# A change to a kernel

A Trainium2 kernel in raw Bass. Each change is traced through the code before it is run; then its result is given, and at the end why.

## The inputs

From the reference program:

~~~python
kernel_name = 'mk_perceiver_d2_seqx_r8_e2c65c'
~~~

The reference program's inputs, by name, type and shape:

~~~text
x: float32 [4, 128, 128]
ctx_1024: float32 [4, 2048, 128]
L0_xattn_Wq: float32 [128, 128]
L0_xattn_bq: float32 [128]
L0_xattn_Wk: float32 [128, 128]
L0_xattn_bk: float32 [128]
L0_xattn_Wv: float32 [128, 128]
L0_xattn_bv: float32 [128]
L0_xattn_Wo: float32 [128, 128]
L0_xattn_bo: float32 [128]
L0_attn_W_in: float32 [128, 512]
L0_attn_conv_w: float32 [256, 1, 4]
L0_attn_conv_b: float32 [256]
L0_attn_W_x: float32 [256, 40]
L0_attn_W_dt: float32 [8, 256]
L0_attn_b_dt: float32 [256]
L0_attn_A_log: float32 [256, 16]
L0_attn_D: float32 [256]
L0_attn_W_out: float32 [256, 128]
L0_ffn_w_gate: float32 [512, 128]
L0_ffn_w_up: float32 [512, 128]
L0_ffn_w_down: float32 [128, 512]
L1_xattn_Wg: float32 [128, 128]
L1_xattn_bg: float32 [128]
L1_xattn_Wo: float32 [128, 128]
L1_xattn_bo: float32 [128]
L1_attn_w_qkv: float32 [384, 128]
L1_attn_w_proj: float32 [128, 128]
L1_attn_b_proj: float32 [128]
L1_attn_rel_bias_table: float32 [32, 16]
L1_ffn_W1: float32 [512, 128]
L1_ffn_b1: float32 [512]
L1_ffn_W2: float32 [128, 512]
L1_ffn_b2: float32 [128]
~~~

## The kernel

This version passes the check below. Parts that the changes do not touch are left out, as marked.

~~~python
from contextlib import ExitStack
import concourse.bass as bass
from concourse import mybir
ALU = mybir.AluOpType
ACT = mybir.ActivationFunctionType
F32 = mybir.dt.float32
BF16 = mybir.dt.bfloat16
AX = mybir.AxisListType.X
P = 128
NB = 4
D = 128
T = NB * P
NH, HD = 16, 8
HG = 4
NG = NH // HG
KEYS = 2048
NC = KEYS // P
# ... lines 18 to 21 left out
INNER = 512
IC = INNER // P
NDA = 4
# ... lines 25 to 31 stand in the diff
BC = 2 * NS
DBC = 3 * BC + DTR
EARLY = [("x", T), ("ident", P), ("wqT", D), ("wkT", D), ("wvT", D), ("woT", D), ("head_rows", D)]
COLS = [("bq", 1), ("bk", 1), ("bv", 1), ("head_mask", HG), ("conv_w", DH * CONV), ("conv_b", DH), ("b_dt", DH), ("d_skip", DH),
# ... lines 36 to 40 left out
def places(fields):
    at, out = 0, {}
    for name, width in fields:
        out[name] = (at, at + width)
        at += width
    return out, at
def two_layers(nc, early, cols, late, rows, ctx_T, ctx, out):
    st = ExitStack()
    with st:
        def sb(name, shape, dt=F32):
            return st.enter_context(nc.sbuf_tensor(name, shape, dt))
# ... lines 52 to 68 left out
        ident = E("ident")
        ctx_T_sb = sb("ctx_T_sb", [P, NB, NC, P])
# ... lines 71 to 74 left out
        X = [E("x").rearrange("p (b d) -> p b d", b=NB)]
        X += [sb(f"x{i}", [P, NB, D])[:, :, :] for i in range(1, 7)]
        xb = sb("xb", [P, NB, D])
        stats = sb("stats", [P, NB, 6])
        mv = sb("mv", [P, NB, 2])
        lnv = sb("lnv", [P, NB])
        rstd = sb("rstd", [P, NB])
        xn = sb("xn", [P, NB, D])
        xn_T = sb("xn_T", [P, T])
        ones = sb("ones", [P, P])
        eps_col = sb("eps_col", [P, 1])
        round_col = sb("round_col", [P, 1])
        ident_b = sb("ident_b", [P, P], BF16)
        one_hot_b = sb("one_hot_b", [P, BC], BF16)
        v_T = sb("v_T", [P, P])
# ... lines 90 to 96 stand in the diff
        inv_T = sb("inv_T", [NH, P])
        o_T = sb("o_T", [P, P])
        attn_T = sb("attn_T", [P, 2, P])
        region = sb("region", [P, REGION])
        used = {}
        def turn(branch, shape, dt=F32, at=None):
            size = 1
            for n in shape:
                size *= n
            words = size if dt == F32 else size // 2
            at = used.get(branch, 0) if at is None else at
            used[branch] = at + words
            assert used[branch] <= REGION, (branch, used[branch])
            flat = region[:, at:at + words]
            if dt != F32:
                flat = flat.bitcast(dt)
            if len(shape) == 1:
                return flat
            names = "abcdef"[:len(shape)]
            return flat.rearrange(f"p ({' '.join(names)}) -> p {' '.join(names)}", **dict(zip(names, shape)))
        decay = turn("ssm", [NDA, T])
        xi = turn("ssm", [DH, NB, CONV - 1 + P])
        wz = turn("heads", [2, HG, NG, HG, HD], at=used["ssm"])
        u = turn("ssm", [DH, T])
        gate = turn("ssm", [DH, T])
        bc_parts = sb("bc_parts", [3 * BC, T], BF16)
        delta = turn("ssm", [DH, T])
        du = turn("ssm", [DH, T])
        a_neg = sb("a_neg", [P, DH, NS])
        loop_at = used["ssm"]
        conv = turn("ssm", [DH, 2, T])
        sp = turn("ssm", [DH, 3, T])
        bc_rest = turn("ssm", [T])
        dt_low = turn("ssm", [T])
        state = turn("ssm", [3, T], at=loop_at)
        c_sb = turn("ssm", [2, T])
        read = turn("ssm", [3, T])
        y1 = turn("ssm", [DH, T])
        y2 = turn("ssm", [DH, T])
# ... lines 136 to 139 left out
        q_heads = turn("heads", [HG, T], at=loop_at + 1024)
        probs_T = turn("heads", [2 * NG, HG, P])
# ... lines 142 to 151 left out
        q_rnd = turn("swiglu", [NB, D])
        xq = sb("xq", [P, NB, D], BF16)
        xq_T = sb("xq_T", [P, T], BF16)
        sw = turn("swiglu", [2, INNER])
        hid = turn("swiglu", [2, INNER])
        h_abs = sb("h_abs", [P, NB])
        h_step = sb("h_step", [P, NB])
        h_inv = sb("h_inv", [P, NB])
        h_mul = sb("h_mul", [P, NB])
        h_out = sb("h_out", [P, NB])
# ... lines 162 to 168 stand in the diff
        top_c = sb("top_c", [P, NB])
        shift = sb("shift", [P, NB])
        part_sum = sb("part_sum", [P, NB, 4])
        sums = sb("sums", [P, NB])
        inv = sb("inv", [P, NB])
        p2 = turn("gated", [2, 4, 512])
        p2_T = turn("gated", [2, 4, P])
        mix_T = turn("gated", [2, P])
        g_T = turn("gated", [T])
        rel_bias = turn("gated", [NH, P])
# ... lines 179 to 183 left out
        t1 = turn("mlp", [NB, D])
        t2 = turn("mlp", [NB, D])
        h_T = turn("mlp", [IC, T])
        h_ext = sb("h_ext", [P, 2, IC])
        h_r1 = turn("mlp", [IC, T])
# ... lines 189 to 201 stand in the diff
            g_ps g_sb g_scores c_gate_ps c_gate row_max shift p2 p2T p2T_sb mix mix_sb fin
            ext ext_ps ext_diag rng zs xq8 xq8T xq8T_sb hid_ps hid_sb h_round h_q down8""".split()
        S = {n: sem("s_" + n) for n in names}
        ctx_T_in = [sem(f"s_ctx_T_in{b}") for b in range(NB)]
        ctx_in = [sem(f"s_ctx_in{b}") for b in range(NB)]
        def done(ins, name):
            return ins.then_inc(S[name], 1)
        block = st.enter_context(nc.Block())
        @block.sync
        def _(sp_):
            sp_.dma_start(early_sb[:, :], early).then_inc(S["early_in"], 16)
# ... lines 213 to 215 left out
            for b in range(2):
                sp_.dma_start(ctx_T_sb[:, b, :, :], ctx_T[b]).then_inc(ctx_T_in[b], 16)
            sp_.dma_start(late_sb[:, :], late).then_inc(S["late_in"], 16)
            for b in range(2, NB):
                sp_.dma_start(ctx_T_sb[:, b, :, :], ctx_T[b]).then_inc(ctx_T_in[b], 16)
# ... lines 221 to 226 left out
            sp_.wait_ge(S["x_ready"], 2 * NB)
            by_query = bass.AP(bias_dram, P - 1, [[REL + 1, P], [P * (REL + 2), NH], [1, P]])
            sp_.dma_start(rel_bias[:, :, :], by_query).then_inc(S["bias_in"], 16)
            for b in range(NB):
                sp_.wait_ge(S["x_ready"], 5 * NB + b + 1)
                sp_.dma_start(out[b], X[6][:, b, :]).then_inc(S["stored"], 16)
            sp_.wait_ge(S["stored"], 16 * NB)
        @block.gpsimd
        def _(pool):
            steps = [0]
            def link(ins):
                done(ins, "pool_step")
                steps[0] += 1
                pool.wait_ge(S["pool_step"], steps[0])
            done(pool.memset(ones[:, :], 1.0), "ones_set")
            done(pool.memset(k_groups[:, :, :].rearrange("p g k -> p (g k)"), 0.0), "pads")
            link(pool.memset(wz[:, :, :, :, :, :].rearrange("p i j g k d -> p (i j g k d)"), 0.0))
# ... lines 244 to 246 left out
            def add_bias(i, name, n):
                pool.wait_ge(S["rows_in"], 16)
                if i:
                    pool.wait_ge(S["x_ready"], NB * i)
                else:
                    pool.wait_ge(S["early_in"], 16)
                done(pool.tensor_tensor(xb[:, :, :], X[i], row(name)[:, None, :].to_broadcast([P, NB, D]), ALU.add),
                     "xb_ready")
            pool.wait_ge(S["early_in"], 16)
            for i, name in enumerate(("wkT", "wvT")):
                for j in range(HG):
                    done(pool.tensor_copy(wz[:, i, j, :, j, :],
                                          E(name).rearrange("p (g k d) -> p g k d", g=NG, k=HG)[:, :, j, :]), "wz")
# ... lines 260 to 262 left out
            for i, name in enumerate(w_names):
                top_q = 1.0 if i < 3 else 127.0
                link(pool.tensor_scalar(w_tmp[:, 0, :], L(name), w_inv[:, i:i + 1], ROUND, ALU.mult, ALU.add))
                link(pool.tensor_scalar(w_tmp[:, 1, :], w_tmp[:, 0, :], -ROUND, top_q, ALU.add, ALU.min))
                done(pool.tensor_scalar(wq[i][:, :], w_tmp[:, 1, :], -top_q, None, ALU.max), "w_quant")
            for k in range(NS * DH):
# ... lines 269 to 273 left out
                done(pool.tensor_tensor(read[:, k % 3, :], state[:, k % 3, :], c_sb[:, n % 2, :], ALU.mult), "read")
# ... lines 275 to 278 left out
        def _(act):
            steps = [0]
            def link(ins):
# ... lines 282 to 294 stand in the diff
                for g in range(NG):
                    rows = slice(32 * g, 32 * g + 32)
                    ins = act.activation(k_groups[rows, g, v * P:v * P + P], bank[6][rows, 0:P], ACT.Identity,
                                         bias=C("bk")[rows, :])
# ... lines 299 to 305 stand in the diff
                        act.wait_ge(S["neg_max"], w + 1)
                        if w >= 3:
# ... lines 308 to 343 stand in the diff
                done(act.activation(xi[:, hf, :, CONV - 1:], bank[hf][:, :].rearrange("p (b t) -> p b t", b=NB),
                                    ACT.Copy), "xi_sb")
            act.wait_ge(S["res_ps"], DH)
            for hf in range(DH):
                done(act.activation(gate[:, hf, :], bank[2 + hf][:, :], ACT.Silu), "gate_sb")
            for hf in range(DH):
                act.wait_ge(S["conv"], hf + 1)
                done(act.activation(u[:, hf, :], conv[:, hf, 1, :], ACT.Silu, bias=C("conv_b", hf)), "u")
            act.preload_act_table_set("natural_log_exp_and_others")
            act.wait_ge(S["dbc_ps"], 1)
            done(act.activation(dt_low[96:96 + DTR, :], bank[6][96:96 + DTR, :], ACT.Copy), "dt_sb")
            done(act.activation(bc_parts[:, :], bank[6][0:3 * BC, :], ACT.Copy), "bc_hi")
            for hf in range(DH):
                act.wait_ge(S["dt_ps"], hf + 1)
                done(act.activation(sp[:, hf, 0, :], bank[4 + hf][:, :], ACT.Identity, bias=C("b_dt", hf)), "sp_z")
                act.wait_ge(S["sp_z"], hf + 1)
                link(act.activation(sp[:, hf, 1, :], sp[:, hf, 0, :], ACT.Abs))
                link(act.activation(sp[:, hf, 2, :], sp[:, hf, 1, :], ACT.Exp, scale=-1.0))
                done(act.activation(sp[:, hf, 1, :], sp[:, hf, 2, :], ACT.Ln, bias=1.0), "sp_exp")
            act.wait_ge(S["delta"], DH)
            act.wait_ge(S["a_neg"], 1)
            for k in range(NS * DH):
                n, hf = k // DH, k % DH
                if hf == 0:
# ... lines 368 to 370 left out
                    done(act.activation(c_sb[:, n % 2, :], bank[2 + n % 2][:, :], ACT.Copy), "c_sb")
                if k >= NDA:
                    act.wait_ge(S["state"], k - NDA + 1)
# ... lines 374 to 380 stand in the diff
            act.wait_ge(S["q_gate"], 1)
            for b in range(NB + 1):
                if b < NB:
# ... lines 384 to 386 left out
                    done(act.activation(sw[:, b % 2, :], bank[1 + b % 2][:, :], ACT.Silu, scale=q_gate[:, b:b + 1]),
                         "silu")
                if b >= 1:
                    c = b - 1
                    act.wait_ge(S["hqT"], c + 1)
                    if c >= 2:
                        act.wait_ge(S["down"], c - 1)
# ... lines 394 to 401 stand in the diff
                act.wait_ge(S["shift"], b + 1)
                for g in range(4):
                    if b >= 2:
                        act.wait_ge(S["p2T"], 4 * (b - 2) + g + 1)
                    done(act.activation(p2[:, b % 2, g, :], bank[g][:, :], ACT.Exp, bias=shift[:, b:b + 1],
                                        accum_out=part_sum[:, b, g:g + 1]), "p2")
                act.wait_ge(S["mix"], 4 * (b + 1))
# ... lines 409 to 423 stand in the diff
            act.wait_ge(S["zs"], 1)
            for c in range(IC):
                act.wait_ge(S["hid_ps"], c + 1)
                done(act.activation(h_T[:, c, :], bank[c][:, :], ACT.Gelu, scale=zs[:, 0, 5:6],
                                    bias=C("b1", c)), "hid_sb")
            act.wait_ge(S["zs"], 2)
            for c in range(IC):
                done(act.activation(h_r1[:, c, :], h_T[:, c, :], ACT.Identity, scale=zs[:, 1, 1:2], bias=round_col[:, :]),
                     "h_round")
        @block.vector
        def _(dve):
            steps = [0]
            def link(ins):
# ... lines 437 to 456 stand in the diff
                    ins = dve.tensor_copy(v_heads[:, b, j, :, j, :], src[:, :, j, :])
                return ins
            def keys_values(v):
                dve.wait_ge(S["v_tok_ps"], v + 1)
                done(place_values(v, bank[6][:, 2 * P:3 * P]), "v_sb")
            def weight_steps():
                dve.wait_ge(S["late_in"], 16)
                for i, name in enumerate(w_names):
                    done(dve.tensor_reduce(w_red[:, i:i + 1], L(name), AX, ALU.add if i < 3 else ALU.max,
# ... lines 466 to 469 left out
                link(dve.tensor_scalar(w_scale[:, 0:3], bank[6][:, 0:3], 1.0 / (INNER * D), 1e-5, ALU.mult, ALU.max))
                done(dve.tensor_scalar(w_diag[:, :], ident[0:2, 0:2], w_pair[:, 0:1], None, ALU.mult), "w_diag")
                dve.wait_ge(S["w_all"], 1)
                link(dve.tensor_scalar(w_scale[:, 3:5], bank[6][:, 8:10], INV127, 1e-8, ALU.mult, ALU.max))
                done(dve.reciprocal(w_inv[:, :], w_scale[:, :]), "w_scaled")
            def queries(ph, b):
                dve.wait_ge(S["q_ps"], ph + 1)
                dve.wait_ge(S["cols_in"], 16)
                cols = slice(b * P, b * P + P)
                for j in range(HG):
                    if ph == 0:
                        ins = dve.tensor_scalar(q_heads[:, j, cols], bank[5][:, cols], C("bq"), C("head_mask", j),
                                                ALU.add, ALU.mult)
                    else:
                        ins = dve.tensor_scalar(q_heads[:, j, cols], bank[5][:, cols], C("head_mask", j), None,
                                                ALU.mult)
# ... lines 486 to 506 stand in the diff
                        dve.wait_ge(S["scores"], w + 1)
                        src = bank[t % 3][:, :].rearrange("p (h k) -> p h k", h=HG)
                        if ph == 0:
                            if w >= 4:
                                dve.wait_ge(S["probs"], w - 3)
                            done(dve.tensor_reduce(neg_max[:, w % 4, :], src, AX, ALU.max, negate=True), "neg_max")
                        else:
# ... lines 514 to 526 stand in the diff
                        dve.wait_ge(S["kv_ps"], NB + 2)
                        done(place_values(t - 1, bank[7][:, (t - 1) * P:t * P]), "v_sb")
                    if 0 <= t - 2 < 4 * NB:
                        w = ph * 16 + t - 2
                        dve.wait_ge(S["probs_T_ps"], w + 1)
                        if w // NG >= 2:
                            dve.wait_ge(S["pv"], w // NG - 1)
                        done(dve.tensor_copy(probs_T[:, w % (2 * NG)].rearrange("p h k -> p (h k)"),
                                             bank[3 + w % 2][:, :]), "probs_T_sb")
                    if t % NG == 0 and 4 <= t <= 4 * NB:
                        v = ph * NB + (t - 4) // NG
                        dve.wait_ge(S["probs"], 4 * v + 4)
                        if v >= 2:
                            dve.wait_ge(S["invT_ps"], v - 1)
                        done(dve.reciprocal(inv_sum[:, v % 2, :], row_sum[:, v % 2, :]), "inv_sum")
                    if t % NG == 1 and 5 <= t <= 4 * NB + 1:
                        v = ph * NB + (t - 5) // NG
                        dve.wait_ge(S["invT_ps"], v + 1)
                        if v >= 1:
                            dve.wait_ge(S["spread_ps"], v)
                        done(dve.tensor_copy(inv_T[:, :], bank[7][0:NH, 0:P]), "invT_sb")
                    if ph == 0 and t % NG == 3 and t // NG + 1 < NB:
                        keys_values(t // NG + 1)
                    if ph == 0 and t == 3 * NG + 2:
                        weight_steps()
            def range_of_all(i, pair):
                dve.wait_ge(S["ext_ps"], 2 * i + 1)
                link(dve.tensor_reduce(ext_row[:, i:i + 1], bank[7][0:2, 384:512], AX, ALU.max))
                done(dve.tensor_scalar(ext_diag[:, i, :], ident[0:2, 0:2], ext_row[:, i:i + 1], None, ALU.mult), "ext_diag")
                dve.wait_ge(S["ext_ps"], 2 * i + 2)
                link(dve.tensor_copy(rng[:, i, :], bank[7][:, 256:258]))
            def affine_scale(i, w):
                z = zs[:, i, :]
                link(dve.tensor_tensor(z[:, 6:7], rng[:, i, 0:1], rng[:, i, 1:2], ALU.add))
                link(dve.tensor_scalar(z[:, 0:1], z[:, 6:7], INV255, 1e-8, ALU.mult, ALU.max))
                link(dve.reciprocal(z[:, 1:2], z[:, 0:1]))
                link(dve.tensor_tensor(z[:, 5:6], z[:, 0:1], w_scale[:, w:w + 1], ALU.mult))
                link(dve.tensor_scalar(z[:, 7:8], rng[:, i, 1:2], z[:, 1:2], ROUND, ALU.mult, ALU.add))
                link(dve.tensor_scalar(z[:, 6:7], z[:, 7:8], -ROUND, -128.0, ALU.add, ALU.add))
                link(dve.tensor_scalar(z[:, 2:3], z[:, 6:7], -128.0, 127.0, ALU.max, ALU.min))
                link(dve.tensor_scalar(z[:, 3:4], z[:, 2:3], -1.0, ROUND - 128.0, ALU.mult, ALU.add))
                done(dve.tensor_scalar(z[:, 4:5], z[:, 2:3], -1.0, ROUND + 127.0, ALU.mult, ALU.add), "zs")
                dve.wait_ge(S["zs"], i + 1)
# ... lines 570 to 581 stand in the diff
                acc = [conv[:, hf, j, :].rearrange("p (b t) -> p b t", b=NB) for j in range(2)]
                link(dve.tensor_scalar(acc[0], taps[0], C("conv_w", hf * CONV), None, ALU.mult))
                link(dve.scalar_tensor_tensor(acc[1], taps[1], C("conv_w", hf * CONV + 1), acc[0], ALU.mult, ALU.add))
                link(dve.scalar_tensor_tensor(acc[0], taps[2], C("conv_w", hf * CONV + 2), acc[1], ALU.mult, ALU.add))
                done(dve.scalar_tensor_tensor(acc[1], taps[3], C("conv_w", hf * CONV + 3), acc[0], ALU.mult, ALU.add),
                     "conv")
            dve.wait_ge(S["bc_hi"], 1)
            for lo_row in (BC, 2 * BC):
                rest = bank[6] if lo_row == BC else bc_rest
                rows3 = [(BC, 2 * BC), (2 * BC, 3 * BC)] if lo_row == BC else [(2 * BC, 3 * BC)]
                for r0, r1 in rows3:
                    link(dve.tensor_tensor(bc_rest[r0:r1, :], rest[r0:r1, :], bc_parts[r0:r1, :], ALU.subtract))
                    link(dve.tensor_copy(bc_parts[r0:r1, :], bc_rest[r0:r1, :]))
            done(dve.tensor_copy(bc_rest[0:BC, 0:1], bc_rest[BC:2 * BC, 0:1]), "bc_parts")
            for hf in range(DH):
# ... lines 597 to 599 left out
                done(dve.tensor_tensor(delta[:, hf, :], du[:, hf, :], sp[:, hf, 1, :], ALU.add), "delta")
            dve.wait_ge(S["delta"], DH)
            dve.wait_ge(S["u"], DH)
            for hf in range(DH):
                link(dve.tensor_tensor(du[:, hf, :], delta[:, hf, :], u[:, hf, :], ALU.mult))
            for k in range(NS * DH):
# ... lines 606 to 610 left out
                done(dve.tensor_tensor(drive[:, :], du[:, hf, :], bank[n % 2][:, :], ALU.mult), "drive")
# ... lines 612 to 615 left out
                done(dve.tensor_tensor_scan(state[:, k % 3, :], decay[:, k % NDA, :], drive[:, :], 0.0,
                                            ALU.mult, ALU.add), "state")
            dve.wait_ge(S["gate_sb"], DH)
            for hf in range(DH):
                dve.wait_ge(S["y"], DH * (NS - 1) + hf + 1)
                link(dve.scalar_tensor_tensor(y1[:, hf, :], u[:, hf, :], C("d_skip", hf), bank[6 + hf][:, :],
                                              ALU.mult, ALU.add))
                done(dve.tensor_tensor(y2[:, hf, :], y1[:, hf, :], gate[:, hf, :], ALU.mult), "y2")
            for b in range(NB):
                dve.wait_ge(S["out_ps"], b + 1)
                done(dve.tensor_tensor(X[2][:, b, :], bank[b][:, 0:P], X[1][:, b, :], ALU.add), "x_ready")
            layer_norm(2)
            dve.wait_ge(S["xn"], 3 * NB)
            link(dve.tensor_reduce(q_abs[:, :], xn[:, :, :], AX, ALU.max, apply_absolute_value=True))
            link(dve.tensor_scalar(q_step[:, :], q_abs[:, :], 1e-5, None, ALU.max))
            link(dve.reciprocal(q_inv[:, :], q_step[:, :]))
            link(dve.tensor_scalar(q_mul[:, :], q_inv[:, :], 127.0, None, ALU.mult))
            for b in range(NB):
                link(dve.tensor_scalar(q_rnd[:, b, :], xn[:, b, :], q_mul[:, b:b + 1], ROUND, ALU.mult, ALU.add))
            done(dve.tensor_scalar(xq[:, :, :], q_rnd[:, :, :], -ROUND, None, ALU.add), "xq")
            dve.wait_ge(S["w_scaled"], 1)
            done(dve.tensor_scalar(q_gate[:, :], q_step[:, :], w_scale[:, 0:1], INV127, ALU.mult, ALU.mult), "q_gate")
            link(dve.tensor_scalar(q_up[:, :], q_step[:, :], w_scale[:, 1:2], INV127, ALU.mult, ALU.mult))
            for b in range(NB):
# ... lines 640 to 642 left out
                done(dve.scalar_tensor_tensor(hid[:, r, :], bank[3 + r][:, :], q_up[:, b:b + 1], sw[:, r, :],
                                              ALU.mult, ALU.mult), "hid")
# ... lines 645 to 648 left out
                link(dve.tensor_scalar(h_mul[:, b:b + 1], h_inv[:, b:b + 1], 127.0, None, ALU.mult))
                link(dve.tensor_scalar(h_rnd[:, r, :], hid[:, r, :], h_mul[:, b:b + 1], ROUND, ALU.mult, ALU.add))
                if b >= 2:
                    dve.wait_ge(S["hqT"], b - 1)
                done(dve.tensor_scalar(hq[:, r, :], h_rnd[:, r, :], -ROUND, None, ALU.add), "hq")
                link(dve.tensor_scalar(h_out[:, b:b + 1], h_step[:, b:b + 1], w_scale[:, 2:3], INV127,
                                       ALU.mult, ALU.mult))
                if b >= 1:
                    dve.wait_ge(S["down"], b)
                    done(dve.scalar_tensor_tensor(X[3][:, b - 1, :], bank[0 if b % 2 else 7][:, 0:D],
                                                  h_out[:, b - 1:b], X[2][:, b - 1, :], ALU.mult, ALU.add), "x_ready")
            dve.wait_ge(S["down"], NB)
            done(dve.scalar_tensor_tensor(X[3][:, NB - 1, :], bank[7][:, 0:D],
                                          h_out[:, NB - 1:NB], X[2][:, NB - 1, :], ALU.mult, ALU.add), "x_ready")
            layer_norm(3)
# ... lines 664 to 666 left out
            def maxima(b):
# ... lines 668 to 672 left out
                link(dve.tensor_tensor(top_c[:, b:b + 1], top[:, b:b + 1], c_gate[:, b:b + 1], ALU.add))
                done(dve.tensor_tensor(shift[:, b:b + 1], c_gate[:, b:b + 1], top_c[:, b:b + 1], ALU.subtract), "shift")
            def finish_gated(b):
                dve.wait_ge(S["p2"], 4 * b + 4)
                link(dve.tensor_reduce(sums[:, b:b + 1], part_sum[:, b, :], AX, ALU.add))
# ... lines 678 to 680 left out
                done(dve.scalar_tensor_tensor(X[4][:, b, :], bank[7][:, 128 + (b % 2) * P:256 + (b % 2) * P],
                                              inv[:, b:b + 1], xb[:, b, :], ALU.mult, ALU.add), "x_ready")
# ... lines 683 to 690 left out
                if b + 1 < NB:
                    maxima(b + 1)
                finish_gated(b)
# ... lines 694 to 700 stand in the diff
            done(dve.tensor_reduce(ext[:, 0, 1:2], flat, AX, ALU.min, negate=True), "ext")
            range_of_all(0, ext)
            affine_scale(0, 3)
            link(dve.tensor_scalar(t1[:, :, :], xn[:, :, :], zs[:, 0, 1:2], ROUND, ALU.mult, ALU.add))
            link(dve.tensor_scalar(t2[:, :, :], t1[:, :, :], zs[:, 0, 3:4], zs[:, 0, 4:5], ALU.max, ALU.min))
            done(dve.tensor_scalar(xq[:, :, :], t2[:, :, :], -ROUND, None, ALU.add), "xq8")
# ... lines 707 to 713 left out
            for c in range(IC):
                dve.wait_ge(S["h_round"], c + 1)
                link(dve.tensor_scalar(h_r2[:, c % 2, :], h_r1[:, c, :], zs[:, 1, 3:4], zs[:, 1, 4:5], ALU.max, ALU.min))
                done(dve.tensor_scalar(h_q[:, c, :], h_r2[:, c % 2, :], -ROUND, None, ALU.add), "h_q")
            dve.wait_ge(S["xb_ready"], 4)
            for b in range(NB):
                dve.wait_ge(S["down8"], b + 1)
                done(dve.scalar_tensor_tensor(X[6][:, b, :], bank[4 + b][:, 0:D], zs[:, 1, 5:6], xb[:, b, :],
                                              ALU.mult, ALU.add), "x_ready")
        @block.tensor
# ... lines 724 to 746 stand in the diff
                done(pe.transpose(bank[6][:, 2 * P:3 * P], v_T[:, :], ident), "v_tok_ps")
            def weight_steps():
                pe.wait_ge(S["late_in"], 16)
                pe.wait_ge(S["ones_set"], 2)
                pe.wait_ge(S["w_red"], 5)
                mm(bank[6][:, 0:3], ones[:, :], w_red[:, 0:3])
                pe.transpose(bank[6][0:2, P:2 * P], w_red[:, 3:5], ident)
                done(mm(bank[6][0:NH, 2 * P:4 * P], L("bias_table")[0:NBUCKET, :], L("bias_hot")[0:NBUCKET, :]), "bias_vec")
                pe.wait_ge(S["w_diag"], 1)
# ... lines 756 to 774 stand in the diff
                        w = ph * 16 + t - 2
                        pe.wait_ge(S["probs"], w + 1)
                        if w >= 2:
                            pe.wait_ge(S["probs_T_sb"], w - 1)
                        for j in range(HG):
                            ins = pe.transpose(bank[3 + w % 2][:, j * P:j * P + P], probs[:, w % 3, j, :], ident)
                        done(ins, "probs_T_ps")
                    if t % NG == 1 and 5 <= t <= 4 * NB + 1:
                        b = (t - 5) // NG
                        v = ph * NB + b
                        pe.wait_ge(S["inv_sum"], v + 1)
                        if b >= 1:
                            pe.wait_ge(S["x_ready"], (0 if ph == 0 else 4 * NB) + b)
# ... lines 788 to 794 stand in the diff
                        pe.wait_ge(S["v_sb"], v + 1)
# ... lines 796 to 801 stand in the diff
                                         v_heads[:, b, j, g].rearrange("p k d -> p (k d)"),
                                         probs_T[:, (4 * v + g) % (2 * NG), j, :], j == 0, j == HG - 1)
# ... lines 804 to 823 stand in the diff
                done(mm(bank[2 + hf][:, :], L("w_in")[:, (2 + hf) * P:(3 + hf) * P], xn_T[:, :]), "res_ps")
            for hf in range(DH):
                pe.wait_ge(S["u"], hf + 1)
                ins = mm(bank[6][0:DBC, :], L("w_x")[:, hf * DBC:(hf + 1) * DBC], u[:, hf, :], hf == 0, hf == DH - 1)
            done(ins, "dbc_ps")
            pe.wait_ge(S["dt_sb"], 1)
            for hf in range(DH):
                done(mm(bank[4 + hf][:, :], L("w_dt")[96:96 + DTR, hf * P:hf * P + P], dt_low[96:96 + DTR, :]), "dt_ps")
            pe.wait_ge(S["bc_parts"], 1)
            pe.wait_ge(S["consts"], 2)
            def spread(n):
# ... lines 835 to 838 left out
                done(mm(bank[n % 2][:, :], one_hot_b[0:3 * BC, n:n + 1].to_broadcast([3 * BC, P]), bc_parts[:, :]),
# ... lines 840 to 842 left out
                done(mm(bank[2 + n % 2][:, :], one_hot_b[0:3 * BC, NS + n:NS + n + 1].to_broadcast([3 * BC, P]),
# ... lines 844 to 846 left out
            for k in range(NS * DH):
                n, hf = k // DH, k % DH
                pe.wait_ge(S["read"], k + 1)
                done(mm(bank[6 + hf][:, :], ident, read[:, k % 3, :], n == 0, n == NS - 1), "y")
# ... lines 851 to 853 left out
            for b in range(NB):
                for hf in range(DH):
                    ins = mm(bank[b][:, 0:P], y2[:, hf, b * P:b * P + P],
# ... lines 857 to 865 left out
            def down(b):
                pe.wait_ge(S["hqT_sb"], b + 1)
                if b >= 2:
                    pe.wait_ge(S["x_ready"], 2 * NB + b - 1)
                for c in range(IC):
                    ins = mm(bank[7 if b % 2 else 0][:, 0:D], hq_T[:, b % 2, c, :], wq[2][:, c * P:c * P + P],
                             c == 0, c == IC - 1)
                done(ins, "down")
            def gate_up(b):
                if b >= 2:
                    pe.wait_ge(S["silu"], b - 1)
                done(mm(bank[1 + b % 2][:, :], xq_T[:, b * P:b * P + P], wq[0][:, :]), "gate_ps")
                if b >= 2:
                    pe.wait_ge(S["hid"], b - 1)
                done(mm(bank[3 + b % 2][:, :], xq_T[:, b * P:b * P + P], wq[1][:, :]), "up_ps")
            gate_up(0)
            gate_up(1)
            for b in range(NB):
# ... lines 884 to 887 left out
                for c in range(IC):
                    ins = pe.transpose(turned_h[:, c * P:c * P + P], hq[:, b % 2, c * P:c * P + P], ident_b[:, :])
                done(ins, "hqT")
# ... lines 891 to 897 stand in the diff
            done(ins, "c_gate_ps")
            pe.wait_ge(S["g_sb"], 1)
            def gated_scores(b, g):
                if b >= 1:
                    pe.wait_ge(S["p2"], 4 * (b - 1) + g + 1)
                done(mm(bank[g][:, :], g_T[:, b * P:b * P + P],
                        ctx_T_sb[:, b, 4 * g:4 * g + 4, :].rearrange("p c k -> p (c k)")), "g_scores")
            def mix(b, g):
# ... lines 906 to 910 left out
                for c in range(4):
                    ins = mm(bank[6][:, (b % 2) * P:(b % 2) * P + P], ctx_sb[:, b, 4 * g + c, :], p2_T[:, w % 2, c, :],
# ... lines 913 to 916 left out
            for b in range(NB):
                for g in range(4):
# ... lines 919 to 922 left out
                    for c in range(4):
                        ins = pe.transpose(bank[4 + w % 2][:, c * P:c * P + P], p2[:, b % 2, g, c * P:c * P + P], ident)
# ... lines 925 to 930 left out
                pe.wait_ge(S["mix_sb"], b + 1)
                if b >= 1:
                    pe.wait_ge(S["x_ready"], 3 * NB + b)
# ... lines 934 to 940 stand in the diff
                ins = mm(bank[7][:, b * P:b * P + P], xn_T[:, b * P:b * P + P], L("wqkvT")[:, 2 * D:3 * D])
            done(ins, "kv_ps")
            attention(1)
            def extremes(i):
                pe.wait_ge(S["ext"], i + 1)
                done(pe.transpose(bank[7][0:2, 384:512], ext[:, i, :], ident), "ext_ps")
                pe.wait_ge(S["ext_diag"], i + 1)
                done(mm(bank[7][:, 256:258], ones[0:2, :], ext_diag[:, i, :]), "ext_ps")
# ... lines 949 to 954 left out
            for c in range(IC):
                done(mm(bank[c][:, :], wq[3][:, c * P:c * P + P], xq_T[:, :]), "hid_ps")
            extremes(1)
            pe.wait_ge(S["h_q"], IC)
            for b in range(NB):
                for c in range(IC):
                    ins = mm(bank[4 + b][:, 0:D], h_q[:, c, b * P:b * P + P], wq[4][:, c * P:c * P + P],
# ... lines 962 to 975 left out
def packed(inputs):
    import numpy as np
    a = {k: np.asarray(v) for k, v in inputs.items()}
    def rows_of(m, at=0):
        out = np.zeros((P, m.shape[1]), np.float32)
        out[at:at + m.shape[0]] = m
# ... lines 982 to 986 left out
    head_mask = np.zeros((P, HG), np.float32)
    one_hot = np.zeros((P, BC), np.float32)
    for p in range(P):
        head_mask[p, p // HD % HG] = HD ** -0.5
# ... lines 991 to 997 left out
    early = {"x": a["x"].transpose(1, 0, 2).reshape(P, T), "ident": np.eye(P, dtype=np.float32),
# ... lines 999 to 1011 left out
    return {
        "early": np.ascontiguousarray(np.concatenate([early[n] for n, _ in EARLY], 1)),
        "cols": np.ascontiguousarray(np.concatenate([cols[n] for n, _ in COLS], 1)),
# ... lines 1015 to 1029 left out
~~~

## The check

Each version is built for the chip and then run in the instruction-level simulator with its race detector on. The run must end, and the outputs must be finite and agree with the reference within bounds. A version can fail by a data race, a semaphore race, a deadlock, NaN or inf, wrong values, a read of memory that it has not written, or a refusal by the build. The simulator fills memory that was never written with NaN and refuses most reads of bytes that still belong to an earlier tile.

## Change 1, to the kernel above

~~~diff
--- before.py
+++ after.py
@@ -25,7 +25,7 @@
 NBUCKET = 32
 EPS = 1e-5
 REGION = 14400
-LOWEST = -3.4e38
+HIGHEST = 3.4e38
 ROUND = 12582912.0
 INV255 = 1.0 / 255.0
 INV127 = 1.0 / 127.0
@@ -90,7 +90,6 @@
         k_groups = sb("k_groups", [P, NG, T])
         v_heads = sb("v_heads", [P, NB, HG, NG, HG, HD])
         neg_max = sb("neg_max", [P, 4, HG])
-        top4 = sb("top4", [P, HG])
         probs = sb("probs", [P, 3, HG, P])
         row_sum = sb("row_sum", [P, 2, NH])
         inv_sum = sb("inv_sum", [P, 2, NH])
@@ -162,7 +161,7 @@
         h_rnd = turn("swiglu", [2, INNER])
         hq = turn("swiglu", [2, INNER], BF16)
         hq_T = turn("swiglu", [2, IC, P], BF16)
-        biased = turn("self", [3, HG, P])
+        neg_biased = turn("self", [3, HG, P])
         c_gate = sb("c_gate", [P, NB])
         row_max = sb("row_max", [P, NB, 4])
         top = sb("top", [P, NB])
@@ -189,13 +188,15 @@
         h_r2 = turn("mlp", [2, T])
         h_q = turn("mlp", [IC, T], BF16)
         bank = [st.enter_context(nc.psum_tensor(f"bank{i}", [P, 512], F32)) for i in range(8)]
+        def turned_xn(n, b):
+            return bank[5][:, P:2 * P] if n == 1 else bank[7 - b % 2 * 4][:, b * P:b * P + P]
         names = """early_in cols_in late_in rows_in bias_out bias_in stored
             consts ones_set act_step dve_step pool_step
             w_red w_diag w_all w_scaled w_quant
             bias_vec bias_sb
             ln_mv ln_rstd xn xnT xnT_sb x_ready xb_ready
             q_ps q_heads wz kv_ps k_sb vT_sb v_tok_ps v_sb
-            scores biased neg_max probs probs_T_ps probs_T_sb pv inv_sum invT_ps invT_sb spread_ps o_sb attn proj
+            scores neg_max probs probs_T_ps probs_T_sb pv inv_sum invT_ps invT_sb spread_ps o_sb attn proj
             xi_ps xi_sb conv u res_ps gate_sb dbc_ps bc_hi bc_rest bc_parts dt_sb dt_ps sp_z sp_exp delta du a_neg pads
             b_ps c_ps c_sb decay drive state read y y2 out_ps
             xq q_gate xqT xqT_sb gate_ps up_ps silu hid hq hqT hqT_sb down
@@ -282,13 +283,13 @@
                 done(ins, "act_step")
                 steps[0] += 1
                 act.wait_ge(S["act_step"], steps[0])
-            def rsqrt_var(i):
-                act.wait_ge(S["ln_mv"], NB * (i + 1))
-                link(act.activation(lnv[:, :], mv[:, :, 1], ACT.Ln, bias=eps_col[:, :]))
-                done(act.activation(rstd[:, :], lnv[:, :], ACT.Exp, scale=-0.5), "ln_rstd")
-            def copy_xn_T(n):
-                act.wait_ge(S["xnT"], n + 1)
-                done(act.activation(xn_T[:, :], bank[7][:, :], ACT.Copy), "xnT_sb")
+            def rsqrt_var(i, b):
+                act.wait_ge(S["ln_mv"], NB * i + b + 1)
+                link(act.activation(lnv[:, b:b + 1], mv[:, b, 1:2], ACT.Ln, bias=eps_col[:, :]))
+                done(act.activation(rstd[:, b:b + 1], lnv[:, b:b + 1], ACT.Exp, scale=-0.5), "ln_rstd")
+            def copy_xn_T(n, b):
+                act.wait_ge(S["xnT"], NB * n + b + 1)
+                done(act.activation(xn_T[:, b * P:b * P + P], turned_xn(n, b), ACT.Copy), "xnT_sb")
             def keys_values(v):
                 act.wait_ge(S["kv_ps"], v + 1)
                 act.wait_ge(S["pads"], 1)
@@ -299,7 +300,7 @@
                 done(ins, "k_sb")
                 done(act.activation(v_T[:, :], bank[6][:, P:2 * P], ACT.Identity, bias=C("bv")), "vT_sb")
             def attention(ph):
-                for t in range(4 * NB + 6):
+                for t in range(4 * NB + 9):
                     if t < 4 * NB:
                         w = ph * 16 + t
                         v, g = w // NG, t % NG
@@ -308,36 +309,40 @@
                             act.wait_ge(S["probs_T_ps"], w - 2)
                         if g == 0 and v >= 2:
                             act.wait_ge(S["inv_sum"], v - 1)
-                        src = bank[t % 3][:, :].rearrange("p (h k) -> p h k", h=HG) if ph == 0 else biased[:, t % 3]
+                        src = bank[t % 3][:, :].rearrange("p (h k) -> p h k", h=HG) if ph == 0 else neg_biased[:, t % 3]
                         for j in range(HG):
                             h = HG * g + j
                             ins = act.activation(probs[:, w % 3, j, :], src[:, j, :], ACT.Exp,
-                                                 bias=neg_max[:, w % 4, j:j + 1],
+                                                 bias=neg_max[:, w % 4, j:j + 1], scale=1.0 if ph == 0 else -1.0,
                                                  accum_out=row_sum[:, v % 2, h:h + 1])
                         done(ins, "probs")
                     if ph == 0 and t % NG == 2 and t // NG + 1 < NB:
                         keys_values(t // NG + 1)
-                    if t >= 6 and t % NG == 2:
+                    if t % NG == 2 and 6 <= t <= 4 * NB + 2:
                         v = ph * NB + (t - 6) // NG
                         act.wait_ge(S["pv"], v + 1)
                         if v >= 1:
                             act.wait_ge(S["attn"], v)
                         done(act.activation(o_T[:, :], bank[5][:, 0:P], ACT.Copy), "o_sb")
+                    if t >= 10 and t % NG == 2:
+                        rsqrt_var(1 if ph == 0 else 5, (t - 10) // NG)
+                    if ph == 0 and t >= 12 and t % NG == 0:
+                        copy_xn_T(1, (t - 12) // NG)
             act.preload_act_table_set("natural_log_exp_and_others")
             act.wait_ge(S["cols_in"], 16)
             done(act.activation(one_hot_b[:, :], C("one_hot", 0, BC), ACT.Copy), "consts")
             act.wait_ge(S["early_in"], 16)
             done(act.activation(ident_b[:, :], ident, ACT.Copy), "consts")
             act.wait_ge(S["ones_set"], 2)
-            rsqrt_var(0)
-            copy_xn_T(0)
+            for b in range(NB):
+                rsqrt_var(0, b)
+            for b in range(NB):
+                copy_xn_T(0, b)
             keys_values(0)
             attention(0)
             link(act.activation(sp[:, 0, 0, 0:DH * NS], C("a_log", 0, DH * NS), ACT.Exp))
             done(act.activation(a_neg[:, :, :].rearrange("p a n -> p (a n)"), sp[:, 0, 0, 0:DH * NS], ACT.Copy,
                                 scale=-1.0), "a_neg")
-            rsqrt_var(1)
-            copy_xn_T(1)
             act.wait_ge(S["pads"], 4)
             for hf in range(DH):
                 act.wait_ge(S["xi_ps"], hf + 1)
@@ -374,7 +379,8 @@
                 dst = decay[:, k % NDA, :].rearrange("p (b t) -> p b t", b=NB)[:, :, 1:]
                 src = delta[:, hf, :].rearrange("p (b t) -> p b t", b=NB)[:, :, 1:]
                 done(act.activation(dst, src, ACT.Exp, scale=a_neg[:, hf, n:n + 1]), "decay")
-            rsqrt_var(2)
+            for b in range(NB):
+                rsqrt_var(2, b)
             act.preload_act_table_set("silu_and_others")
             act.wait_ge(S["xqT"], 1)
             done(act.activation(xq_T[:, :], bank[7][:, 0:256].bitcast(BF16), ACT.Copy), "xqT_sb")
@@ -394,8 +400,10 @@
                     done(act.activation(hq_T[:, c % 2].rearrange("p c t -> p (c t)"),
                                         bank[5 + c % 2][:, 0:256].bitcast(BF16), ACT.Copy), "hqT_sb")
             act.preload_act_table_set("natural_log_exp_and_others")
-            rsqrt_var(3)
-            copy_xn_T(2)
+            for b in range(NB):
+                rsqrt_var(3, b)
+            for b in range(NB):
+                copy_xn_T(2, b)
             act.wait_ge(S["g_ps"], 1)
             done(act.activation(g_T[:, :], bank[6][:, :], ACT.Copy), "g_sb")
             for b in range(NB):
@@ -409,15 +417,16 @@
                 if b >= 2:
                     act.wait_ge(S["fin"], b - 1)
                 done(act.activation(mix_T[:, b % 2, :], bank[6][:, (b % 2) * P:(b % 2) * P + P], ACT.Copy), "mix_sb")
-            rsqrt_var(4)
-            copy_xn_T(3)
+            for b in range(NB):
+                rsqrt_var(4, b)
+            for b in range(NB):
+                copy_xn_T(3, b)
             act.wait_ge(S["kv_ps"], NB + 1)
             for g in range(NG):
                 rows = slice(32 * g, 32 * g + 32)
                 ins = act.activation(k_groups[rows, g, :], bank[6][rows, :], ACT.Copy)
             done(ins, "k_sb")
             attention(1)
-            rsqrt_var(5)
             act.preload_act_table_set("gelu_and_others")
             act.wait_ge(S["xq8T"], 1)
             done(act.activation(xq_T[:, :], bank[7][:, 0:256].bitcast(BF16), ACT.Copy), "xq8T_sb")
@@ -437,20 +446,20 @@
                 done(ins, "dve_step")
                 steps[0] += 1
                 dve.wait_ge(S["dve_step"], steps[0])
+            def moments(i, b):
+                if i:
+                    dve.wait_ge(S["x_ready"], NB * (i - 1) + b + 1)
+                link(dve.bn_stats(stats[:, b, :], X[i][:, b, :]))
+                done(dve.bn_aggr(mv[:, b, :], stats[:, b, :]), "ln_mv")
+            def normed(i, b):
+                dve.wait_ge(S["ln_rstd"], NB * i + b + 1)
+                done(dve.tensor_scalar(xn[:, b, :], X[i][:, b, :], mv[:, b, 0:1], rstd[:, b:b + 1],
+                                       ALU.subtract, ALU.mult), "xn")
             def layer_norm(i):
-                if i:
-                    dve.wait_ge(S["x_ready"], NB * i)
-                else:
-                    dve.wait_ge(S["early_in"], 16)
                 for b in range(NB):
-                    link(dve.bn_stats(stats[:, b, :], X[i][:, b, :]))
+                    moments(i, b)
                 for b in range(NB):
-                    done(dve.bn_aggr(mv[:, b, :], stats[:, b, :]), "ln_mv")
-                dve.wait_ge(S["ln_mv"], NB * (i + 1))
-                dve.wait_ge(S["ln_rstd"], i + 1)
-                for b in range(NB):
-                    done(dve.tensor_scalar(xn[:, b, :], X[i][:, b, :], mv[:, b, 0:1], rstd[:, b:b + 1],
-                                           ALU.subtract, ALU.mult), "xn")
+                    normed(i, b)
             def place_values(b, src):
                 src = src.rearrange("p (g j d) -> p g j d", g=NG, j=HG)
                 for j in range(HG):
@@ -486,21 +495,24 @@
                 done(ins, "q_heads")
             def attention(ph):
                 i_out = 1 if ph == 0 else 5
-                for t in range(4 * NB + 6):
-                    if t >= 7 and t % NG == 3:
+                for t in range(4 * NB + 9):
+                    if t % NG == 3 and 7 <= t <= 4 * NB + 3:
                         v = ph * NB + (t - 7) // NG
                         dve.wait_ge(S["o_sb"], v + 1)
                         dve.wait_ge(S["spread_ps"], v + 1)
                         if v >= 2:
                             dve.wait_ge(S["proj"], v - 1)
                         done(dve.tensor_tensor(attn_T[:, v % 2, :], o_T[:, :], bank[7][:, P:2 * P], ALU.mult), "attn")
-                    if t >= 9 and t % NG == 1:
+                    if t % NG == 1 and 9 <= t <= 4 * NB + 5:
                         b = (t - 9) // NG
                         v = ph * NB + b
                         dve.wait_ge(S["proj"], v + 1)
                         dve.wait_ge(S["xb_ready"], 1 if ph == 0 else 3)
                         done(dve.tensor_tensor(X[i_out][:, b, :], bank[7][:, 2 * P:3 * P], xb[:, b, :], ALU.add),
                              "x_ready")
+                        moments(i_out, b)
+                    if t >= 11 and t % NG == 3:
+                        normed(i_out, (t - 11) // NG)
                     if t < 4 * NB:
                         w = ph * 16 + t
                         b, g = t // NG, t % NG
@@ -514,13 +526,10 @@
                             dve.wait_ge(S["bias_in"], 16)
                             dve.wait_ge(S["probs"], w - 2)
                             for j in range(HG):
-                                ins = dve.tensor_tensor_reduce(biased[:, t % 3, j, :], src[:, j, :],
-                                                               rel_bias[:, HG * g + j, :], 1.0, LOWEST,
-                                                               ALU.add, ALU.max, top4[:, j:j + 1])
-                            done(ins, "biased")
-                            dve.wait_ge(S["biased"], t + 1)
-                            done(dve.tensor_scalar(neg_max[:, w % 4, :], top4[:, :], -1.0, None, ALU.mult), "neg_max")
-                            dve.wait_ge(S["neg_max"], w + 1)
+                                ins = dve.tensor_tensor_reduce(neg_biased[:, t % 3, j, :], src[:, j, :],
+                                                               rel_bias[:, HG * g + j, :], -1.0, HIGHEST,
+                                                               ALU.add, ALU.min, neg_max[:, w % 4, j:j + 1])
+                            done(ins, "neg_max")
                     if 1 <= t < NB:
                         queries(ph, t)
                     if ph == 1 and 1 <= t <= NB:
@@ -570,12 +579,12 @@
             done(dve.memset(eps_col[:, :], EPS), "ones_set")
             dve.wait_ge(S["ones_set"], 2)
             link(dve.memset(round_col[:, :], ROUND))
+            dve.wait_ge(S["early_in"], 16)
             layer_norm(0)
             queries(0, 0)
             dve.wait_ge(S["pads"], 2)
             keys_values(0)
             attention(0)
-            layer_norm(1)
             for hf in range(DH):
                 dve.wait_ge(S["xi_sb"], hf + 1)
                 taps = [xi[:, hf, :, j:j + P] for j in range(CONV)]
@@ -694,7 +703,6 @@
             layer_norm(4)
             queries(1, 0)
             attention(1)
-            layer_norm(5)
             dve.wait_ge(S["xn"], 6 * NB)
             flat = xn[:, :, :].rearrange("p b d -> p (b d)")
             link(dve.tensor_reduce(ext[:, 0, 0:1], flat, AX, ALU.max))
@@ -724,23 +732,29 @@
         def _(pe):
             def mm(dst, lhsT, rhs, start=True, stop=True):
                 return pe.matmul(dst, lhsT, rhs, start=start, stop=stop)
-            def turn_xn(i, n):
-                for b in range(NB):
-                    pe.wait_ge(S["xn"], NB * i + b + 1)
-                    ins = pe.transpose(bank[7][:, b * P:b * P + P], xn[:, b, :], ident)
-                done(ins, "xnT")
-                pe.wait_ge(S["xnT_sb"], n + 1)
-            def keys_values(v):
+            def turn_xn(i, n, b):
+                pe.wait_ge(S["xn"], NB * i + b + 1)
+                if n == 1:
+                    pe.wait_ge(S["o_sb"], min(b + 3, NB))
+                    if b >= 1:
+                        pe.wait_ge(S["xnT_sb"], NB * n + b)
+                elif b >= 2:
+                    pe.wait_ge(S["xnT_sb"], NB * n + b - 1)
+                done(pe.transpose(turned_xn(n, b), xn[:, b, :], ident), "xnT")
+            def keep_warm(n, at):
+                for _ in range(n):
+                    mm(bank[at][:, 0:2 * P], ones[:, :].bitcast(BF16)[:, 0:P], ones[:, :].bitcast(BF16))
+            def keys_values(v, i):
                 pe.wait_ge(ctx_T_in[v], 16)
                 if v >= 1:
                     pe.wait_ge(S["v_sb"], v)
-                for i in range(2):
-                    for j in range(HG):
-                        for g in range(NG):
-                            ins = mm(bank[6][32 * g:32 * g + 32, i * P:i * P + P],
-                                     wz[:, i, j, g].rearrange("p k d -> p (k d)"),
-                                     ctx_T_sb[:, v, HG * g + j, :], j == 0, j == HG - 1)
-                done(ins, "kv_ps")
+                for j in range(HG):
+                    for g in range(NG):
+                        ins = mm(bank[6][32 * g:32 * g + 32, i * P:i * P + P],
+                                 wz[:, i, j, g].rearrange("p k d -> p (k d)"),
+                                 ctx_T_sb[:, v, HG * g + j, :], j == 0, j == HG - 1)
+                if i == 1:
+                    done(ins, "kv_ps")
             def turn_values(v):
                 pe.wait_ge(S["k_sb"], v + 1)
                 pe.wait_ge(S["vT_sb"], v + 1)
@@ -756,19 +770,19 @@
                 done(mm(bank[6][:, 8:10], ones[0:2, :], w_diag[:, :]), "w_all")
             def attention(ph):
                 w_o = E("woT") if ph == 0 else L("w_projT")
-                for t in range(4 * NB + 6):
+                for t in range(4 * NB + 9):
                     if t < 4 * NB:
                         b, g = t // NG, t % NG
                         pe.wait_ge(S["k_sb"], b + 1 if ph == 0 else NB + 1)
                         pe.wait_ge(S["q_heads"], ph * NB + b + 1)
                         if t >= 3:
-                            pe.wait_ge(S["probs" if ph == 0 else "biased"], t - 2)
+                            pe.wait_ge(S["probs" if ph == 0 else "neg_max"], ph * 16 + t - 2)
                         for j in range(HG):
                             ins = mm(bank[t % 3][:, j * P:j * P + P],
                                      q_heads[:, j, b * P:b * P + P], k_groups[:, g, b * P:b * P + P])
                         done(ins, "scores")
-                    if ph == 0 and t % NG == 1 and t // NG + 1 < NB:
-                        keys_values(t // NG + 1)
+                    if ph == 0 and t % NG < 2 and t // NG + 1 < NB:
+                        keys_values(t // NG + 1, t % NG)
                     if ph == 0 and t % NG == 3 and t // NG + 1 < NB:
                         turn_values(t // NG + 1)
                     if 0 <= t - 2 < 4 * NB:
@@ -788,7 +802,7 @@
                         elif ph == 1:
                             pe.wait_ge(S["v_sb"], 2 * NB)
                         done(pe.transpose(bank[7][0:NH, 0:P], inv_sum[:, v % 2, :], ident), "invT_ps")
-                    if t % NG == 2 and t >= 6:
+                    if t % NG == 2 and 6 <= t <= 4 * NB + 2:
                         b = (t - 6) // NG
                         v = ph * NB + b
                         pe.wait_ge(S["probs_T_sb"], 4 * v + 4)
@@ -796,6 +810,8 @@
                         pe.wait_ge(S["q_heads"], (ph + 1) * NB)
                         if v >= 1:
                             pe.wait_ge(S["o_sb"], v)
+                        if ph == 0 and b >= 2:
+                            pe.wait_ge(S["xnT_sb"], NB + b - 1)
                         for j in range(HG):
                             for g in range(NG):
                                 ins = mm(bank[5][32 * g:32 * g + 32, 0:P],
@@ -804,20 +820,26 @@
                         done(ins, "pv")
                         pe.wait_ge(S["invT_sb"], v + 1)
                         done(mm(bank[7][:, P:2 * P], E("head_rows")[0:NH, :], inv_T[:, :]), "spread_ps")
-                    if t % NG == 0 and t >= 8:
+                    if ph == 0 and t % NG == 0 and t >= 12:
+                        turn_xn(1, 1, (t - 12) // NG)
+                    if t % NG == 0 and 8 <= t <= 4 * NB + 4:
                         v = ph * NB + (t - 8) // NG
                         pe.wait_ge(S["attn"], v + 1)
                         done(mm(bank[7][:, 2 * P:3 * P], attn_T[:, v % 2, :], w_o), "proj")
                     if ph == 0 and t == 3 * NG + 2:
                         weight_steps()
             pe.wait_ge(S["early_in"], 16)
-            turn_xn(0, 0)
+            for b in range(NB):
+                turn_xn(0, 0, b)
+            pe.wait_ge(S["xnT_sb"], NB)
             done(mm(bank[5][:, :], E("wqT"), xn_T[:, :]), "q_ps")
+            keep_warm(16, 4)
             pe.wait_ge(S["wz"], 2 * HG)
-            keys_values(0)
+            keys_values(0, 0)
+            keys_values(0, 1)
             turn_values(0)
             attention(0)
-            turn_xn(1, 1)
+            pe.wait_ge(S["xnT_sb"], 2 * NB)
             for hf in range(DH):
                 done(mm(bank[hf][:, :], L("w_in")[:, hf * P:hf * P + P], xn_T[:, :]), "xi_ps")
             for hf in range(DH):
@@ -891,7 +913,9 @@
                 if b + 2 < NB:
                     gate_up(b + 2)
                 down(b)
-            turn_xn(3, 2)
+            for b in range(NB):
+                turn_xn(3, 2, b)
+            pe.wait_ge(S["xnT_sb"], 3 * NB)
             done(mm(bank[6][:, :], L("wgT"), xn_T[:, :]), "g_ps")
             for b in range(NB):
                 ins = mm(bank[7][:, b:b + 1], xn_T[:, b * P:b * P + P], C("bg"))
@@ -934,7 +958,9 @@
                 else:
                     pe.wait_ge(S["c_gate"], 1)
                 done(mm(bank[7][:, 128 + (b % 2) * P:256 + (b % 2) * P], mix_T[:, b % 2, :], L("wo1")), "fin")
-            turn_xn(4, 3)
+            for b in range(NB):
+                turn_xn(4, 3, b)
+            pe.wait_ge(S["xnT_sb"], 4 * NB)
             done(mm(bank[5][:, :], L("wqkvT")[:, 0:D], xn_T[:, :]), "q_ps")
             done(mm(bank[6][:, :], L("wqkvT")[:, D:2 * D], xn_T[:, :]), "kv_ps")
             for b in range(NB):
~~~

### Trace

1. Hunks in order.
 - Constants: `LOWEST` goes, `HIGHEST = 3.4e38` comes; `top4` is removed; `biased` becomes `neg_biased` with the same shape.
 - `turned_xn` picks bank 5 columns 128:256 for n=1, otherwise bank 7 or bank 3. The semaphore `biased` goes.
 - ACT: `rsqrt_var` and `copy_xn_T` work per block; attention runs t=0..24; the exp scale is -1 in phase 1; o_sb is bounded to t<=18; layer norm 1 and 5 statistics and the n=1 copies move inside attention.
 - DVE: `moments`/`normed` per block, moved into attention for layers 1 and 5; the reduce writes `neg_max` directly.
 - PE: `turn_xn` per block with new waits on `o_sb` and `xnT_sb`; `keep_warm` on bank 4; `keys_values` split in halves; pv gets an `xnT_sb` wait; the n=1 transposes sit at t=12, 16, 20, 24.

2. `HIGHEST` and the reduce. `neg_max[:, w % 4, j:j + 1]` receives the minimum of the negated biased scores, which is the negated maximum if the scale applies to the sum. ACT then computes exp(-neg_biased + neg_max), consistent with that reading. The Trainium skill does not say where the scale of this instruction acts. Slot reuse: window w writes neg_max slot w%4 and neg_biased slot t%3 after `dve.wait_ge(S["probs"], w - 2)`, so window w-3 has been read by ACT. Both slots are free.

3. PE score waits in phase 1. `wait_ge(S["neg_max"], ph * 16 + t - 2)`: at t=3 this is 17, and neg_max reaches 17 when phase 1's window 0 has been reduced from bank 0. PE then rewrites bank 3%3=0. In phase 0 it waits on probs >= 1 at t=3. Each count names the window whose bank is reused.

4. Layer norm 0. DVE waits early_in, then `moments(0, b)` raises ln_mv to 1..4. ACT's `rsqrt_var(0, b)` waits b+1 and raises ln_rstd to 1..4; `normed(0, b)` waits the same numbers. All four moments precede the first normed, so nothing waits on a later item. The removed all-block waits are covered by the per-block ones: ln_rstd b+1 follows ln_mv b+1.

5. `turn_xn(0, 0, b)`. Blocks 0 and 1 use banks 7 and 3. Block 2 returns to bank 7 after xnT_sb >= 1, block 3 to bank 3 after xnT_sb >= 2. PE and ACT therefore never share a bank. `wait_ge(S["xnT_sb"], NB)` precedes q_ps, which reads all of xn_T.

6. `keep_warm(16, 4)` reads `ones` without its own wait. Can this run before Pool's memset? ACT waits `ones_set` >= 2, which needs both Pool's memset of ones and DVE's eps_col, before any copy_xn_T; PE has seen xnT_sb=4. The memset is ordered before it. The operands are bf16 views, 128 stationary columns and 256 moving, with a 256-column fp32 output inside one bank. Bank 4 is next written by PE itself at t=3.

7. Split `keys_values`. For v=1, the i=0 half runs at t=0 and the i=1 half at t=1. It writes bank 6 columns 0:128 then 128:256, after v_sb >= 1; ACT's reads of block 0 were covered by k_sb and vT_sb in `turn_values(0)`. The starting matmul of the second half clears written bits of the bank, but the first half has finished accumulating. kv_ps rises once, after i=1, as ACT expects.

8. Layer norm 1 inside attention(0), first trip. PE issues proj for v=0 at t=8. DVE at t=9 adds it into X[1] block 0, x_ready becomes 1, and `moments(1, 0)` raises ln_mv to 5. ACT at t=10 runs `rsqrt_var(1, 0)`, giving ln_rstd=5. DVE at t=11 waits 5 and raises xn to 5. PE's `turn_xn(1, 1, 0)` at t=12 waits xn >= 5, which is reachable.

9. The next line in that call, for n=1, is `pe.wait_ge(S["o_sb"], min(b + 3, NB))`. With b=0 the target is 3. Who raises o_sb, and when?
 - ACT: `if t % NG == 2 and 6 <= t <= 4 * NB + 2`, after `act.wait_ge(S["pv"], v + 1)`. The trips are t=6 (v=0, o_sb=1), t=10 (v=1, o_sb=2), t=14 (v=2, o_sb=3), t=18 (v=3, o_sb=4).
 - PE raises pv at t=6, 10, 14, 18 under the same condition. Before t=12 it has issued pv only for v=0 and v=1.

10. At t=12, can PE get past that wait? o_sb=3 needs ACT's t=14 copy, which waits pv >= 3. The third pv is issued by PE at t=14, behind the blocked wait at t=12 in PE's own program. The wait stops PE, so no later matmul is issued. The cycle is PE(t=12) -> o_sb 3 -> ACT(t=14) -> pv 3 -> PE(t=14).

11. Could the count be higher from elsewhere? o_sb is a semaphore of step 1 per `done`. Its only printed increment is the one in ACT's attention, and that body is printed in full. attention(0) is the first call, so no earlier pass has raised it. The placement of `turn_xn` is also plain: it follows the pv block within iteration t, and t=12 does not meet `t % NG == 2`. The value is 2 for ever.

12. Later trips for comparison: b=1 at t=16 asks for 4 while pv 4 is issued at t=18, the same cycle. At t=20 and 24 the target 4 is satisfiable. Values of 2, 3, 4 would match the issued pvs at t=12, 16 and 20, so the bank 5 guard is one block too far ahead.

13. Pv wait `wait_ge(S["xnT_sb"], NB + b - 1)`: at t=14, b=2, it asks for 5, raised by ACT's copy at t=12 if PE transposes first. That pairing is sound by itself but is never reached.

14. Remaining places, briefly. n=2: bank 7's down results and bank 3's up results are read by DVE before layer 3's xn, so PE's xn wait orders the reuse. n=3: bank 3's g_scores are read by ACT before p2=16, which `finish_gated` waits for, and bank 7's fin is read before x_ready. Layer 5: normed at t=11, 15, 19, 23 and moments at 9, 13, 17, 21 mirror phase 0 and have no transpose, so `xn` reaches 24. No other cycle appears there.

15. Weighing. Nothing printed before t=12 shows a race or an unwritten read. The convention of step 2 is unconfirmed, but it matters only in phase 1, after the stall. The cycle of step 10 exists on every schedule, because it comes from program order on PE and the counts alone. The forecast is that the kernel hangs in attention(0), with PE waiting for o_sb >= 3, ACT soon waiting for PE's later work, and DVE behind them.

Verdict before the run: it deadlocks (chance of passing: 2 in 100).

### Result

The version deadlocked.

~~~text
DeadlockException: Deadlock detected!
simulate(): machine quiescent with 24 timeline(s) still parked — deadlock:
  core 0 I-101: parked on SemWait { wait: SyncWait { sync_type: semaphore, id: 115, ant_name: Some("s_w_scaled"), wait_mode: sem_ge_imm, wait_value: Some(1), wait_reg: None }, receive_overhead_ns: 35 }
  core 0 I-1032: parked on SemWait { wait: SyncWait { sync_type: semaphore, id: 146, ant_name: Some("s_proj"), wait_mode: sem_ge_imm, wait_value: Some(2), wait_reg: None }, receive_overhead_ns: 11 }
  core 0 I-2482: parked on SemWait { wait: SyncWait { sync_type: semaphore, id: 144, ant_name: Some("s_o_sb"), wait_mode: sem_ge_imm, wait_value: Some(3), wait_reg: None }, receive_overhead_ns: 29 }
[cut]
~~~

## Trying a fix

Steps 9 to 12 found it: I-2482, `s_o_sb` at 3, is PE's blocked wait in `turn_xn` at t=12. I-1032, `s_proj` at 2, is DVE at t=13 behind it; I-101, `s_w_scaled`, is likely Pool. The count must equal the pvs already issued: 2, 3, 4, 4.

~~~diff
--- before.py
+++ after.py
@@ -736,5 +736,5 @@
                 pe.wait_ge(S["xn"], NB * i + b + 1)
                 if n == 1:
-                    pe.wait_ge(S["o_sb"], min(b + 3, NB))
+                    pe.wait_ge(S["o_sb"], min(b + 2, NB))
                     if b >= 1:
                         pe.wait_ge(S["xnT_sb"], NB * n + b)
~~~

At t=12, 16, 20 and 24 PE now waits for `o_sb` 2, 3, 4 and 4, each following an already issued pv, so ACT has left bank 5 before the transpose. The later pvs wait for `xnT_sb` 5 and 6, from the copies at t=12 and 16. No space is added. The main risk is hidden until phase 1: whether the scale of -1.0 in `tensor_tensor_reduce` acts on the sum. A pass is likely. Chance of passing: 87 in 100.

The patched version passed the check.

The run confirms that the cycle is gone and that no second fault shows in the simulator; the patched version was not run on a chip. The patch cures the fault and gives up nothing of the change. "The count must equal the pvs already issued" is too strong: the waits for `xn` 5, 6, 7 and 8 at t=12, 16, 20 and 24 already imply `o_sb` 2, 3, 4 and 4. Naming Pool for `s_w_scaled` rests on left-out lines, and the try calls it only likely. No other place needs mending.

## Why change 1 failed

The deciding rule comes from the code: an engine that waits for an increment which depends on its own later instruction never proceeds. Before the change the layer norm 1 transposes came after `attention(0)` and went to bank 7, so every `pv` had been issued and bank 5 needed no such guard. A chip would hang as well (not run), since the semaphore values are the same there.

The trace in hindsight. Steps 9 and 10 decided it, and step 12 already gave the working values for the trips at t=12, 16 and 20. Step 10 routes the cycle through ACT at t=14. ACT parks earlier, at t=12 in `copy_xn_T(1, 0)`, where it waits for `xnT` 5, but the dependence that the step names is real. Step 2 left the scale convention of `tensor_tensor_reduce` open. The patched version keeps those lines and passes, so that doubt is settled for the simulator only. The pass bears out step 6, `keep_warm`, and step 7, the split `keys_values`, in the simulator only, and no run tested either alone. Step 11 rests on the printed ACT body, which shows the only printed increment.

To carry over. When an instruction is moved inside a software-pipelined loop and guarded by a count, list at which trips the same engine issues the work behind that count, and check that each target is at most the number already issued before that wait.
